# Pre-norm causal attention followed by a top-2 mixture-of-experts feed-forward layer

A Trainium2 kernel in Tile, and a series of changes to it. Each change is traced through the code, then its result is given.

The first phase loops over eight sequences: it normalizes and transposes `x`, runs causal softmax attention 128 rows at a time, routes every token to two of eight experts, and scatters the normalized rows into per-expert regions of `rows_h` in DRAM by indirect DMA. `plan_tiles` then turns the token counts into a table of up to `NS` = 71 row tiles, giving for each its first row in `rows_h` and its expert's offset in `w_all`. The second phase fetches one 128-row tile per table entry, runs that expert's gated network on the tensor, scalar and vector engines, and scatters the results into `rows_y`; the expert networks of the entries from `SURE` on sit under nested runtime `tc.If` blocks. The last phase computes the remaining shared-expert outputs and adds the weighted expert rows to the residual sums. Tile orders tile accesses with its own semaphores, and manual dependencies make the first fetch wait for every dispatched row.

## The reference

~~~python
import numpy as np
import jax
import jax.numpy as jnp
def _softmax(x, axis=-1):
    return jax.nn.softmax(x, axis=axis)
def _gelu(x):
    return jax.nn.gelu(x, approximate=True)
def _silu(x):
    return jax.nn.silu(x)
def _sigmoid(x):
    return jax.nn.sigmoid(x)
def _layernorm(x, axis=-1, eps=1e-05):
    m = jnp.mean(x, axis=axis, keepdims=True)
    v = jnp.var(x, axis=axis, keepdims=True)
    return (x - m) / jnp.sqrt(v + eps)
def _scatter_add(tgt, idx, src, axis=0):
    return tgt.at[idx].add(src)
def _segment_sum(src, seg, n):
    return jax.ops.segment_sum(src, seg, n)
kernel_name = 'mk_seq_preln_d1_jaxref_r4_f75eec'
def setup_inputs(seed: int=0):
    np.random.seed(seed)
    _w = jnp.asarray
    def _L0_attn_setup():
        import jax, jax.numpy as jnp
        import numpy as np
        D_IN = 256
        D_OUT = 256
        key = jax.random.key(seed)
        kx, kq, kk, kv = jax.random.split(key, 4)
        x = jax.random.normal(kx, (4, 512, D_IN), dtype=jnp.float32)
        s = 1.0 / np.sqrt(D_IN)
        Wq = jax.random.uniform(kq, (D_IN, D_OUT), jnp.float32, -s, s)
        Wk = jax.random.uniform(kk, (D_IN, D_OUT), jnp.float32, -s, s)
        Wv = jax.random.uniform(kv, (D_IN, D_OUT), jnp.float32, -s, s)
        return {'x': x, 'Wq': Wq, 'Wk': Wk, 'Wv': Wv}
    _L0_attn_in = _L0_attn_setup()
    def _L0_ffn_setup():
        import jax, jax.numpy as jnp
        import numpy as np
        B, S, H = (2, 512, 256)
        E_ROUTED = 8
        TOP_K = 2
        I = 512
        key = jax.random.key(seed)
        ks = jax.random.split(key, 9)
        s = 0.02
        return {'x': jax.random.normal(ks[0], (B, S, H), dtype=jnp.float32), 'shared_gate': jax.random.normal(ks[1], (I, H), dtype=jnp.float32) * s, 'shared_up': jax.random.normal(ks[2], (I, H), dtype=jnp.float32) * s, 'shared_down': jax.random.normal(ks[3], (H, I), dtype=jnp.float32) * s, 'gate_w': jax.random.normal(ks[4], (E_ROUTED, H, I), dtype=jnp.float32) * s, 'up_w': jax.random.normal(ks[5], (E_ROUTED, H, I), dtype=jnp.float32) * s, 'down_w': jax.random.normal(ks[6], (E_ROUTED, I, H), dtype=jnp.float32) * s, 'router_w': jax.random.normal(ks[7], (E_ROUTED, H), dtype=jnp.float32) * s, 'routing_bias': jnp.zeros((E_ROUTED,), dtype=jnp.float32)}
    _L0_ffn_in = _L0_ffn_setup()
    _d = {'L0_attn_x': _L0_attn_in['x'], 'L0_attn_Wq': _L0_attn_in['Wq'], 'L0_attn_Wk': _L0_attn_in['Wk'], 'L0_attn_Wv': _L0_attn_in['Wv'], 'L0_ffn_shared_gate': _L0_ffn_in['shared_gate'], 'L0_ffn_shared_up': _L0_ffn_in['shared_up'], 'L0_ffn_shared_down': _L0_ffn_in['shared_down'], 'L0_ffn_gate_w': _L0_ffn_in['gate_w'], 'L0_ffn_up_w': _L0_ffn_in['up_w'], 'L0_ffn_down_w': _L0_ffn_in['down_w'], 'L0_ffn_router_w': _L0_ffn_in['router_w'], 'L0_ffn_routing_bias': _L0_ffn_in['routing_bias']}
    _x0 = _d['L0_attn_x']
    _d['L0_attn_x'] = jax.random.normal(jax.random.fold_in(jax.random.key(seed), 1), (8, 512, 256), dtype=_x0.dtype)
    del _x0
    return _d
def reference(L0_attn_x, L0_attn_Wq, L0_attn_Wk, L0_attn_Wv, L0_ffn_shared_gate, L0_ffn_shared_up, L0_ffn_shared_down, L0_ffn_gate_w, L0_ffn_up_w, L0_ffn_down_w, L0_ffn_router_w, L0_ffn_routing_bias):
    def _L0_attn_ref(x, Wq, Wk, Wv):
        import jax, jax.numpy as jnp
        import numpy as np
        D_IN = 256
        D_OUT = 256
        n = x.shape[1]
        q = jnp.einsum('bnd,de->bne', x, Wq)
        k = jnp.einsum('bnd,de->bne', x, Wk)
        v = jnp.einsum('bnd,de->bne', x, Wv)
        scores = jnp.einsum('bqe,bke->bqk', q, k)
        causal = jnp.tril(jnp.ones((n, n), dtype=bool))
        scores = jnp.where(causal, scores, -jnp.inf)
        attn = jax.nn.softmax(scores / jnp.sqrt(jnp.float32(k.shape[-1])), axis=-1)
        return jnp.einsum('bqk,bke->bqe', attn, v)
    def _L0_ffn_ref(x, shared_gate, shared_up, shared_down, gate_w, up_w, down_w, router_w, routing_bias):
        import jax, jax.numpy as jnp
        import numpy as np
        B, S, H = (2, 512, 256)
        E_ROUTED = 8
        TOP_K = 2
        I = 512
        b, s, h = x.shape
        shared = jnp.einsum('bsi,hi->bsh', jax.nn.silu(jnp.einsum('bsh,ih->bsi', x, shared_gate)) * jnp.einsum('bsh,ih->bsi', x, shared_up), shared_down)
        logits = jnp.einsum('bsh,eh->bse', x, router_w) + routing_bias
        probs = jax.nn.sigmoid(logits)
        scores, indices = jax.lax.top_k(probs, TOP_K)
        scores = scores / jnp.sum(scores, axis=-1, keepdims=True)
        t = b * s
        xf = x.reshape(t, h)
        idx = indices.reshape(t, TOP_K)
        sc = scores.reshape(t, TOP_K)
        w = jnp.zeros((t, E_ROUTED), dtype=x.dtype)
        w = w.at[jnp.arange(t)[:, None], idx].add(sc)
        g = jax.nn.silu(jnp.einsum('th,ehi->tei', xf, gate_w))
        u = jnp.einsum('th,ehi->tei', xf, up_w)
        combined = jnp.einsum('tei,eih,te->th', g * u, down_w, w)
        return shared + combined.reshape(b, s, h)
    x = L0_attn_x
    x = x + _L0_attn_ref(_layernorm(x, axis=-1), L0_attn_Wq, L0_attn_Wk, L0_attn_Wv)
    x = x + _L0_ffn_ref(_layernorm(x, axis=-1), L0_ffn_shared_gate, L0_ffn_shared_up, L0_ffn_shared_down, L0_ffn_gate_w, L0_ffn_up_w, L0_ffn_down_w, L0_ffn_router_w, L0_ffn_routing_bias)
    return x
_drawn_inputs = setup_inputs
def setup_inputs(seed=0):
    import zlib
    import numpy as np
    out = dict(_drawn_inputs(seed))
    spreads = {'L0_ffn_routing_bias': (0.0, 0.8)}
    factors = {'L0_ffn_gate_w': 3.398,
     'L0_ffn_up_w': 3.355,
     'L0_ffn_down_w': 3.355,
     'L0_ffn_router_w': 3.923,
     'L0_ffn_shared_gate': 2.858,
     'L0_ffn_shared_up': 2.692,
     'L0_ffn_shared_down': 2.703}
    for name, (base, spread) in spreads.items():
        noise = np.random.default_rng([zlib.crc32(name.encode()), seed]).standard_normal(out[name].shape)
        drawn = base * np.exp(spread * noise) if base else spread * noise
        out[name] = jnp.asarray(drawn.astype(out[name].dtype))
    for name, factor in factors.items():
        out[name] = (out[name] * factor).astype(out[name].dtype)
    return out
~~~

## The kernel

This version passes the check below.

~~~python
from contextlib import ExitStack
import concourse.bass as bass
import concourse.tile as tile
from concourse import mybir
from concourse.bass import ds, ts
from concourse.masks import make_causal_mask, make_identity, make_upper_triangular
from concourse._compat import with_exitstack
F32 = mybir.dt.float32
I32 = mybir.dt.int32
AF = mybir.ActivationFunctionType
ALU = mybir.AluOpType
AX = mybir.AxisListType
PSUM = bass.MemoryType.PSUM
DRAM = bass.MemoryType.DRAM
P = 128
EPS = 1e-5
MASKED = -1e30
SYNC = mybir.DependencyInfo(mybir.DependencyClass.Sync, mybir.DependencyReason.DATA)
IN_TABLE = "the table's entries are worked out below from counts of tokens, and lie within these bounds for any counts"
@with_exitstack
def kernel_body(
    ctx: ExitStack,
    tc: tile.TileContext,
    x: bass.AP,
    wq: bass.AP,
    wk: bass.AP,
    wv: bass.AP,
    sh_gate: bass.AP,
    sh_up: bass.AP,
    sh_down: bass.AP,
    gate_w: bass.AP,
    up_w: bass.AP,
    down_w: bass.AP,
    router: bass.AP,
    r_bias: bass.AP,
    out: bass.AP,
):
    nc = tc.nc
    B, S, D = x.shape
    E, _, I = gate_w.shape
    TOP = 2
    NT = S // P
    ND = D // P
    NI = I // P
    NALL = B * NT
    T = B * S
    NS = (TOP * T + E * (P - 1)) // P
    OWN = T + P
    SPARE = NS - TOP * T // P
    MEAN = TOP * T // P + E // 2
    SURE = MEAN - 2
    ROWS = E * OWN + SPARE * P
    WE = 2 * ND * I + NI * D
    W = D + 2
    assert B == E, "each sequence's attention has one expert's weights loaded beside it"
    EARLY = B // 2
    LATE = range(EARLY, B - 1)
    RS = 1.0 / D ** 0.5
    assert D == 256, "the scale of the scores is a power of two, so it goes into a weight exactly"
    const = ctx.enter_context(tc.tile_pool(name="const", bufs=1))
    keep = ctx.enter_context(tc.tile_pool(name="keep", bufs=1))
    small = ctx.enter_context(tc.tile_pool(name="small", bufs=4))
    dram = ctx.enter_context(tc.tile_pool(name="dram", bufs=1, space=DRAM))
    ps_t = ctx.enter_context(tc.tile_pool(name="ps_t", bufs=2, space=PSUM))
    ps_m = ctx.enter_context(tc.tile_pool(name="ps_m", bufs=4, space=PSUM))
    ps_o = ctx.enter_context(tc.tile_pool(name="ps_o", bufs=2, space=PSUM))
    rows_h = dram.tile([ROWS, W], F32, tag="rows_h", name="rows_h")
    rows_y = dram.tile([TOP * T + P, D], F32, tag="rows_y", name="rows_y")
    x2_d = [dram.tile([P, NT, D], F32, tag=f"x2d{b}", name=f"x2d{b}") for b in range(B)]
    sh_d = {b: dram.tile([P, NT, D], F32, tag=f"shd{b}", name=f"shd{b}") for b in range(B) if b not in LATE}
    hT_d = {b: dram.tile([P, ND, S], F32, tag=f"hTd{b}", name=f"hTd{b}") for b in LATE}
    wv_sb = const.tile([P, ND, D], F32, tag="wv", name="wv_sb")
    w_qk = const.tile([P, ND, D], F32, tag="w_qk", name="w_qk")
    r_sb = const.tile([P, ND, E], F32, tag="router", name="r_sb")
    bias_sb = const.tile([P, E], F32, tag="bias", name="bias_sb")
    ident = const.tile([P, P], F32, tag="ident", name="ident")
    make_identity(nc, ident)
    causal = const.tile([P, P], F32, tag="causal", name="causal")
    make_causal_mask(nc, causal, MASKED)
    minus_half = const.tile([P, NT], F32, tag="mhalf", name="minus_half")
    nc.gpsimd.memset(minus_half, -0.5)
    before = const.tile([P, P], F32, tag="before", name="before")
    make_upper_triangular(nc, before, 1.0, diag=False)
    ones = const.tile([P, P], F32, tag="ones", name="ones")
    nc.gpsimd.memset(ones, 1.0)
    order = const.tile([P, NT, E], F32, tag="order", name="order")
    base = const.tile([P, NT, E], F32, tag="base", name="base")
    for e in range(E):
        nc.gpsimd.memset(order[:, :, e : e + 1], float(E - e))
        nc.gpsimd.memset(base[:, :, e : e + 1], float(e * OWN))
    steps = const.tile([P, NALL], F32, tag="steps", name="steps")
    nc.gpsimd.iota(steps, pattern=[[P, NALL]], base=0, channel_multiplier=0,
                   allow_small_or_imprecise_dtypes=True)
    slot_no = const.tile([P, NS], F32, tag="slot_no", name="slot_no")
    nc.gpsimd.iota(slot_no, pattern=[[1, NS]], base=0, channel_multiplier=0,
                   allow_small_or_imprecise_dtypes=True)
    places = const.tile([P, NALL], F32, tag="places", name="places")
    nc.gpsimd.iota(places, pattern=[[TOP * P, NALL]], base=0, channel_multiplier=TOP,
                   allow_small_or_imprecise_dtypes=True)
    zeros = const.tile([P, W], F32, tag="zeros", name="zeros")
    nc.gpsimd.memset(zeros, 0.0)
    nc.gpsimd.memset(zeros[:, D : D + 1], -1.0)
    nc.gpsimd.iota(zeros[:, D + 1 : W], pattern=[[0, 1]], base=TOP * T, channel_multiplier=1,
                   allow_small_or_imprecise_dtypes=True)
    ready = []
    w_all = keep.tile([P, E * WE], F32, tag="w_all", name="w_all")
    w_sh = keep.tile([P, WE], F32, tag="w_sh", name="w_sh")
    def load_expert(dst, g, u, d):
        gu = ND * I
        nc.sync.dma_start(out=dst[:, :gu].rearrange("p (c i) -> p c i", c=ND), in_=g.rearrange("(c p) i -> p c i", p=P))
        nc.sync.dma_start(out=dst[:, gu : 2 * gu].rearrange("p (c i) -> p c i", c=ND), in_=u.rearrange("(c p) i -> p c i", p=P))
        return nc.sync.dma_start(out=dst[:, 2 * gu :].rearrange("p (c h) -> p c h", c=NI), in_=d.rearrange("(c p) h -> p c h", p=P))
    run = keep.tile([P, NT + 1, E], F32, tag="run", name="run")
    nc.gpsimd.memset(run, 0.0)
    hots = [keep.tile([P, NALL, E], F32, tag=f"hot{r}", name=f"hot{r}") for r in range(TOP)]
    tops = [keep.tile([P, NALL], F32, tag=f"top{r}", name=f"top{r}") for r in range(TOP)]
    def stats_of(mv, src, c):
        st = small.tile([P, 6], F32, tag="bnst", name="bnst")
        nc.vector.bn_stats(out=st, in_=src)
        nc.vector.bn_aggr(out=mv[:, c, :], in_=st)
    def rstd_of(rstd, mv):
        n = rstd.shape[1]
        var = small.tile([P, n], F32, tag=f"var{n}", name="var")
        nc.vector.tensor_scalar_add(var, mv[..., 1], EPS)
        nc.gpsimd.tensor_tensor(out=rstd, in0=var, in1=minus_half[:, :n], op=ALU.pow)
    def lands(dma):
        dma = dma.ins
        tc.declare_no_dep(dma, group="dispatched", reason="every token and every blank has rows of its own")
        tc.add_to_no_dep_group("dispatched", dma)
        ready.append(dma)
    def plan_tiles(plan):
        pc = ps_o.tile([P, E], F32, tag="o", name="pc")
        nc.tensor.matmul(pc, lhsT=ones, rhs=run[:, NT, :], start=True, stop=True)
        count = plan.tile([P, E], F32, tag="count", name="count")
        nc.vector.tensor_copy(count, pc)
        blank = plan.tile([P, E], I32, tag="blank", name="blank")
        nc.vector.tensor_tensor(out=blank, in0=count, in1=base[:, 0, :], op=ALU.add)
        for e in range(E):
            row = nc.sync.value_load(blank[0:1, e : e + 1])
            row = nc.s_assert_within(row, e * OWN, e * OWN + T, skip_runtime_bounds_check_because=IN_TABLE)
            lands(nc.sync.dma_start(out=rows_h[ds(row, P), :], in_=zeros))
        more = plan.tile([P, E, NALL], F32, tag="more", name="more")
        nc.vector.tensor_tensor(
            out=more, in0=count.unsqueeze(2).to_broadcast([P, E, NALL]),
            in1=steps.unsqueeze(1).to_broadcast([P, E, NALL]), op=ALU.is_gt,
        )
        tiles = plan.tile([P, E], F32, tag="tiles", name="tiles")
        nc.vector.tensor_reduce(out=tiles, in_=more, axis=AX.X, op=ALU.add)
        ends = plan.tile([P, E], F32, tag="ends", name="ends")
        nc.vector.tensor_tensor_scan(ends, ones[:, :E], tiles, 0.0, ALU.mult, ALU.add)
        by_tile = [P, NS, E]
        past = plan.tile(by_tile, F32, tag="past", name="past")
        nc.vector.tensor_tensor(
            out=past, in0=ends.unsqueeze(1).to_broadcast(by_tile),
            in1=slot_no.unsqueeze(2).to_broadcast(by_tile), op=ALU.is_le,
        )
        whose = plan.tile([P, NS], F32, tag="whose", name="whose")
        nc.vector.tensor_reduce(out=whose, in_=past, axis=AX.X, op=ALU.add)
        nc.vector.tensor_tensor(out=past, in0=past, in1=tiles.unsqueeze(1).to_broadcast(by_tile), op=ALU.mult)
        first = plan.tile([P, NS], F32, tag="first", name="first")
        nc.vector.tensor_reduce(out=first, in_=past, axis=AX.X, op=ALU.add)
        nc.vector.tensor_tensor(out=first, in0=slot_no, in1=first, op=ALU.subtract)
        nc.vector.tensor_scalar(out=first, in0=first, scalar1=float(P), scalar2=None, op0=ALU.mult)
        table = plan.tile([P, 2, NS], I32, tag="table", name="table")
        nc.vector.scalar_tensor_tensor(
            out=table[:, 0, :], in0=whose, scalar=float(OWN), in1=first, op0=ALU.mult, op1=ALU.add
        )
        nc.vector.tensor_scalar(
            out=table[:, 1, :], in0=whose, scalar1=float(E - 1), scalar2=float(WE), op0=ALU.min, op1=ALU.mult
        )
        key = plan.tile([P, NS], F32, tag="key", name="key")
        nc.vector.tensor_scalar(
            out=key, in0=whose, scalar1=-1.0, scalar2=float(E), op0=ALU.mult, op1=ALU.add
        )
        used = plan.tile([P, 1], I32, tag="used", name="used")
        nc.vector.tensor_copy(used, ends[:, E - 1 : E])
        both = plan.tile([P, NALL], F32, tag="both", name="both")
        nc.vector.tensor_tensor(out=both, in0=tops[0], in1=tops[1], op=ALU.add)
        nc.vector.reciprocal(both, both)
        for r in range(TOP):
            nc.vector.tensor_tensor(out=tops[r], in0=tops[r], in1=both, op=ALU.mult)
        return table, key, used
    with ExitStack() as first, ExitStack() as inner:
        beside = first.enter_context(tc.tile_pool(name="beside", bufs=2, side="right"))
        work = inner.enter_context(tc.tile_pool(name="work", bufs=2))
        def fold_qk():
            turned, loaded = [], []
            for n, w in (("q", wq), ("k", wk)):
                t = beside.tile([P, ND, D], F32, tag="hT", name=f"w{n}", bufs=3)
                nc.scalar.dma_start(out=t, in_=w.rearrange("(c p) e -> p c e", p=P))
                loaded.append(t)
            nc.scalar.dma_start(out=wv_sb, in_=wv.rearrange("(c p) e -> p c e", p=P))
            nc.scalar.dma_start(out=r_sb, in_=router.rearrange("(c p) e -> p c e", p=P))
            nc.scalar.dma_start(out=bias_sb, in_=r_bias.to_broadcast([P, E]))
            for n, t in zip("qk", loaded):
                tT = work.tile([P, ND, D], F32, tag="qT", name=f"w{n}T")
                pt = ps_t.tile([P, ND, D], F32, tag="t", name="pt")
                for k in range(ND):
                    for c in range(ND):
                        nc.tensor.transpose(pt[:, k, ts(c, P)], t[:, c, ts(k, P)], ident)
                nc.scalar.copy(tT, pt)
                turned.append(tT)
            wqT, wkT = turned
            for c in range(ND):
                pm = ps_m.tile([P, D], F32, tag="m", name="pm")
                for k in range(ND):
                    nc.tensor.matmul(
                        pm, lhsT=wqT[:, k, ts(c, P)], rhs=wkT[:, k, :],
                        start=(k == 0), stop=(k == ND - 1),
                    )
                nc.scalar.activation(w_qk[:, c, :], pm, AF.Copy, scale=RS)
        def load_x(b):
            t = work.tile([P, NT, D], F32, tag="x", name=f"x{b}", bufs=3)
            last = nc.sync.dma_start(out=t, in_=x[b].rearrange("(c p) d -> p c d", p=P))
            return t, last.ins
        def normalize(row, xb, c, mv, rstd):
            nc.vector.tensor_scalar(
                out=row, in0=xb[:, c, :],
                scalar1=mv[:, c, 0:1], scalar2=rstd[:, c : c + 1],
                op0=ALU.subtract, op1=ALU.mult,
            )
        def turned(rows, dst):
            for k in range(ND):
                pt = ps_t.tile([P, S], F32, tag="t", name="pt")
                for c in range(NT):
                    nc.tensor.transpose(pt[:, ts(c, P)], rows[c][:, ts(k, P)], ident)
                nc.scalar.copy(dst[:, k, :], pt)
        def first_norm(xb):
            mv = small.tile([P, NT, 2], F32, tag="mv", name="mv")
            for c in range(NT):
                stats_of(mv, xb[:, c, :], c)
            rstd = small.tile([P, NT], F32, tag="rstd", name="rstd")
            rstd_of(rstd, mv)
            rows = [work.tile([P, D], F32, tag="xn", name="xn", bufs=4) for c in range(NT)]
            for c in range(NT):
                normalize(rows[c], xb, c, mv, rstd)
            xT = work.tile([P, ND, S], F32, tag="xT", name="xT")
            turned(rows, xT)
            return xT
        def project_q(xT):
            qT = work.tile([P, ND, S], F32, tag="qT", name="qT")
            for m in range(ND):
                pm = ps_m.tile([P, S], F32, tag="m", name="pm")
                for k in range(ND):
                    nc.tensor.matmul(
                        pm, lhsT=w_qk[:, k, ts(m, P)], rhs=xT[:, k, :],
                        start=(k == 0), stop=(k == ND - 1),
                    )
                nc.scalar.copy(qT[:, m, :], pm)
            return qT
        def project_v(xT):
            v = work.tile([P, NT, D], F32, tag="v", name="v")
            for c in range(NT):
                pm = ps_m.tile([P, D], F32, tag="m", name="pm")
                for k in range(ND):
                    nc.tensor.matmul(
                        pm, lhsT=xT[:, k, ts(c, P)], rhs=wv_sb[:, k, :],
                        start=(k == 0), stop=(k == ND - 1),
                    )
                nc.vector.tensor_copy(v[:, c, :], pm)
            return v
        def scores(i, qT, xT):
            n = (i + 1) * P
            sc = ps_m.tile([P, S], F32, tag="m", name="sc")
            for k in range(ND):
                nc.tensor.matmul(
                    sc[:, :n], lhsT=qT[:, k, ts(i, P)], rhs=xT[:, k, :n],
                    start=(k == 0), stop=(k == ND - 1),
                )
            nc.vector.tensor_tensor(out=sc[:, ts(i, P)], in0=sc[:, ts(i, P)], in1=causal, op=ALU.add)
            top = small.tile([P, 1], F32, tag="top", name="top")
            nc.vector.tensor_reduce(out=top, in_=sc[:, :n], axis=AX.X, op=ALU.max, negate=True)
            ex = work.tile([P, S], F32, tag="ex", name="ex")
            tot = small.tile([P, 1], F32, tag="tot", name="tot")
            nc.scalar.activation(ex[:, :n], sc[:, :n], AF.Exp, bias=top, accum_out=tot)
            inv = small.tile([P, 1], F32, tag="inv", name="inv")
            nc.vector.reciprocal(inv, tot)
            return ex, inv
        def attend(xb, i, ex, inv, v, mv, rstd, hn):
            n = (i + 1) * P
            pt = ps_t.tile([P, S], F32, tag="t", name="pt")
            for j in range(i + 1):
                nc.tensor.transpose(pt[:, ts(j, P)], ex[:, ts(j, P)], ident)
            exT = work.tile([P, S], F32, tag="exT", name="exT")
            nc.scalar.copy(exT[:, :n], pt[:, :n])
            av = ps_o.tile([P, D], F32, tag="o", name="av")
            for j in range(i + 1):
                mixed = nc.tensor.matmul(
                    av, lhsT=exT[:, ts(j, P)], rhs=v[:, j, :], start=(j == 0), stop=(j == i)
                )
            summed = nc.vector.scalar_tensor_tensor(
                out=xb[:, i, :], in0=av, scalar=inv, in1=xb[:, i, :], op0=ALU.mult, op1=ALU.add
            )
            stats_of(mv, xb[:, i, :], i)
            rstd_of(rstd[:, i : i + 1], mv[:, i : i + 1, :])
            if i:
                with tc.issue_after(summed.ins):
                    normalize(hn[:, i - 1, :D], xb, i - 1, mv, rstd)
            return mixed.ins
        def route(b, hT, hn):
            pl = ps_o.tile([P, NT, E], F32, tag="o", name="pl")
            for c in range(NT):
                for k in range(ND):
                    nc.tensor.matmul(
                        pl[:, c, :], lhsT=hT[:, k, ts(c, P)], rhs=r_sb[:, k, :],
                        start=(k == 0), stop=(k == ND - 1),
                    )
            wide = [P, NT, E]
            prob = small.tile(wide, F32, tag="prob", name="prob")
            nc.vector.tensor_tensor(out=prob, in0=pl, in1=bias_sb.unsqueeze(1).to_broadcast(wide), op=ALU.add)
            nc.scalar.activation(prob, prob, AF.Exp, scale=-1.0)
            nc.vector.tensor_scalar_add(prob, prob, 1.0)
            nc.vector.reciprocal(prob, prob)
            here = ts(b, NT)
            for r in range(TOP):
                top, hot = tops[r][:, here], hots[r][:, here, :]
                nc.vector.tensor_reduce(out=top, in_=prob, axis=AX.X, op=ALU.max)
                nc.vector.tensor_tensor(
                    out=hot, in0=prob, in1=top.unsqueeze(2).to_broadcast(wide), op=ALU.is_equal
                )
                nc.vector.tensor_tensor(out=hot, in0=hot, in1=order, op=ALU.mult)
                win = small.tile([P, NT], F32, tag="win", name="win")
                nc.vector.tensor_reduce(out=win, in_=hot, axis=AX.X, op=ALU.max)
                nc.vector.tensor_tensor(
                    out=hot, in0=order, in1=win.unsqueeze(2).to_broadcast(wide), op=ALU.is_equal
                )
                if r == 0:
                    nc.vector.tensor_copy(hn[:, :, D], win)
                    nc.vector.tensor_copy(hn[:, :, D + 1], places[:, here])
                    nc.vector.scalar_tensor_tensor(
                        out=prob, in0=hot, scalar=-2.0, in1=prob, op0=ALU.mult, op1=ALU.add
                    )
            mask = small.tile(wide, F32, tag="mask", name="mask")
            nc.vector.tensor_tensor(out=mask, in0=hots[0][:, here, :], in1=hots[1][:, here, :], op=ALU.add)
            if b:
                nc.vector.tensor_copy(run[:, 0, :], run[:, NT, :])
            for c in range(NT):
                nc.vector.tensor_tensor(out=run[:, c + 1, :], in0=run[:, c, :], in1=mask[:, c, :], op=ALU.add)
            pp = ps_o.tile(wide, F32, tag="o", name="pp")
            nc.tensor.matmul(pp, lhsT=before, rhs=mask, start=True, stop=False)
            nc.tensor.matmul(pp, lhsT=ones, rhs=run[:, :NT, :], start=False, stop=True)
            place = small.tile(wide, F32, tag="place", name="place")
            nc.vector.tensor_tensor(out=place, in0=pp, in1=base, op=ALU.add)
            at = small.tile([P, TOP, NT], I32, tag="at", name="at")
            for r in range(TOP):
                pick = small.tile(wide, F32, tag="pick", name="pick")
                nc.vector.tensor_tensor(out=pick, in0=place, in1=hots[r][:, here, :], op=ALU.mult)
                slot = small.tile([P, NT], F32, tag="slot", name="slot")
                nc.vector.tensor_reduce(out=slot, in_=pick, axis=AX.X, op=ALU.add)
                nc.vector.tensor_copy(at[:, r, :], slot)
            return at
        def dispatch(at, hn):
            for c in range(NT):
                for r in range(TOP):
                    lands(nc.gpsimd.indirect_dma_start(
                        out=rows_h[:, :], out_offset=bass.IndirectOffsetOnAxis(ap=at[:, r, c : c + 1], axis=0),
                        in_=hn[:, c, :], in_offset=None,
                    ))
        def shared_beside(b, half, hT):
            n = S // 2
            at = ds(half * n, n)
            gu = ND * I
            hid = beside.tile([P, NI, n], F32, tag="hid", name="hid", bufs=1)
            for m in range(NI):
                pg = ps_m.tile([P, 2, n], F32, tag="m", name="pg")
                for w in range(2):
                    for k in range(ND):
                        nc.tensor.matmul(
                            pg[:, w, :], lhsT=w_sh[:, ds(w * gu + k * I + m * P, P)], rhs=hT[:, k, at],
                            start=(k == 0), stop=(k == ND - 1),
                        )
                sg = beside.tile([P, n], F32, tag="sg", name="sg")
                nc.scalar.activation(sg, pg[:, 0, :], AF.Tanh, scale=0.5)
                nc.vector.scalar_tensor_tensor(
                    out=sg, in0=sg, scalar=1.0, in1=pg[:, 0, :], op0=ALU.add, op1=ALU.mult
                )
                nc.vector.tensor_tensor(out=hid[:, m, :], in0=pg[:, 1, :], in1=sg, op=ALU.mult)
            for j in range(n // P):
                po = ps_o.tile([P, D], F32, tag="o", name="po")
                for m in range(NI):
                    nc.tensor.matmul(
                        po, lhsT=hid[:, m, ts(j, P)], rhs=w_sh[:, ds(2 * gu + m * D, D)],
                        start=(m == 0), stop=(m == NI - 1),
                    )
                sh = beside.tile([P, D], F32, tag="sh", name="sh")
                nc.scalar.activation(sh, po, AF.Copy, scale=0.5)
                nc.sync.dma_start(out=sh_d[b][:, half * (n // P) + j, :], in_=sh)
        xb, _ = load_x(0)
        fold_qk()
        nxt, queued = load_x(1)
        xT = first_norm(xb)
        v = project_v(xT)
        qT = project_q(xT)
        with tc.issue_after(queued):
            queued = load_expert(w_sh, sh_gate, sh_up, sh_down).ins
        waiting = []
        sc = scores(0, qT, xT)
        for b in range(B):
            ahead_x = None
            if b + 2 < B:
                with tc.issue_after(queued):
                    ahead_x, queued = load_x(b + 2)
            ahead_T = first_norm(nxt) if b + 1 < B else None
            with tc.issue_after(queued):
                queued = load_expert(w_all[:, ts(b, WE)], gate_w[b], up_w[b], down_w[b]).ins
            if b == 1:
                for s in range(SPARE):
                    with tc.issue_after(queued):
                        ready.append(nc.sync.dma_start(out=rows_h[ds(E * OWN + s * P, P), :], in_=zeros).ins)
            mv = small.tile([P, NT, 2], F32, tag="mv2", name="mv2")
            rstd = small.tile([P, NT], F32, tag="rstd2", name="rstd2")
            hn = beside.tile([P, NT, W], F32, tag="hn", name="hn")
            for i in range(NT):
                if i + 1 < NT:
                    ahead = scores(i + 1, qT, xT)
                elif ahead_T is not None:
                    qT = project_q(ahead_T)
                    ahead = scores(0, qT, ahead_T)
                mixed = attend(xb, i, *sc, v, mv, rstd, hn)
                sc = ahead
            if ahead_T is not None:
                with tc.issue_after(mixed):
                    v = project_v(ahead_T)
            nc.sync.dma_start(out=x2_d[b], in_=xb)
            hT = beside.tile([P, ND, S], F32, tag="hT", name="hT", bufs=3)
            normalize(hn[:, NT - 1, :D], xb, NT - 1, mv, rstd)
            turned([hn[:, c, :D] for c in range(NT)], hT)
            dispatch(route(b, hT, hn), hn)
            if b in LATE:
                nc.sync.dma_start(out=hT_d[b], in_=hT)
            else:
                waiting += [(b, 0, hT), (b, 1, hT)]
            if b + 1 < B:
                shared_beside(*waiting.pop(0))
                xb, nxt, xT = nxt, ahead_x, ahead_T
        inner.close()
        table, key, used = plan_tiles(ctx.enter_context(tc.tile_pool(name="plan", bufs=1, reuse_waits="tile")))
        while waiting:
            shared_beside(*waiting.pop(0))
    sums = ctx.enter_context(tc.tile_pool(name="sums", bufs=1, side="right", reuse_waits="tile"))
    gu = ND * I
    total = {}
    hT_late = {}
    def bring(b):
        total[b] = sums.tile([P, NT, D], F32, tag=f"total{b}", name=f"total{b}")
        nc.sync.dma_start(out=total[b], in_=x2_d[b])
        if b in LATE:
            if b - EARLY < 2:
                bring_hT(b)
        else:
            sh = sums.tile([P, NT, D], F32, tag="shl", name="shl")
            nc.sync.dma_start(out=sh, in_=sh_d[b])
            nc.vector.tensor_tensor(out=total[b], in0=total[b], in1=sh, op=ALU.add)
    def bring_hT(b):
        hT_late[b] = sums.tile([P, ND, S], F32, tag="hTl", name="hTl", bufs=2)
        nc.sync.dma_start(out=hT_late[b], in_=hT_d[b])
    with tc.tile_pool(name="routed", bufs=2, reuse_waits="tile") as routed:
        last = []
        def fetch(t):
            row = nc.sync.value_load(table[0:1, 0, t : t + 1])
            row = nc.s_assert_within(row, 0, ROWS - P, skip_runtime_bounds_check_because=IN_TABLE)
            h = routed.tile([P, W], F32, tag="h", name="h", bufs=5)
            dma = nc.sync.dma_start(out=h, in_=rows_h[ds(row, P), :])
            if t == 0:
                for other in ready:
                    tc.add_manual_dep(dma.ins, other.name, SYNC, reason="every dispatched row")
            return dma.ins, h
        def turn(h, hT=None):
            pt = ps_t.tile([P, D], F32, tag="t", name="pt")
            for k in range(ND):
                nc.tensor.transpose(pt[:, ts(k, P)], h[:, ts(k, P)], ident)
            if hT is None:
                hT = routed.tile([P, D], F32, tag="hTt", name="hTt")
            nc.scalar.copy(hT, pt)
            return hT
        def expert_up(t, hT):
            w = nc.tensor.value_load(table[0:1, 1, t : t + 1])
            w = nc.s_assert_within(w, 0, (E - 1) * WE, skip_runtime_bounds_check_because=IN_TABLE)
            pg = ps_m.tile([P, I], F32, tag="m", name="pg")
            pu = ps_m.tile([P, I], F32, tag="m", name="pu")
            for dst, off in ((pg, 0), (pu, gu)):
                for k in range(ND):
                    nc.tensor.matmul(
                        dst, lhsT=hT[:, ts(k, P)], rhs=w_all[:, ds(w + (off + k * I), I)],
                        start=(k == 0), stop=(k == ND - 1),
                    )
            sg = routed.tile([P, I], F32, tag="sgt", name="sgt")
            nc.scalar.activation(sg, pg, AF.Silu)
            hid = routed.tile([P, I], F32, tag="hidt", name="hidt")
            nc.vector.tensor_tensor(out=hid, in0=pu, in1=sg, op=ALU.mult)
            return w, hid
        def place_of(t, h, to=None):
            if to is None:
                to = routed.tile([P, 1], I32, tag="to", name="to", bufs=4)
            nc.vector.scalar_tensor_tensor(
                out=to, in0=h[:, D : D + 1], scalar=key[:, t : t + 1], in1=h[:, D + 1 : W],
                op0=ALU.is_equal, op1=ALU.add,
            )
            return to
        def turn_hidden(hid, hidT=None):
            pt = ps_t.tile([P, I], F32, tag="t", name="pt")
            for m in range(NI):
                nc.tensor.transpose(pt[:, ts(m, P)], hid[:, ts(m, P)], ident)
            if hidT is None:
                hidT = routed.tile([P, I], F32, tag="hidT", name="hidT")
            nc.vector.tensor_copy(hidT, pt)
            return hidT
        def expert_down(to, w, hidT):
            po = ps_o.tile([P, D], F32, tag="o", name="po")
            for m in range(NI):
                nc.tensor.matmul(
                    po, lhsT=hidT[:, ts(m, P)], rhs=w_all[:, ds(w + (2 * gu + m * D), D)],
                    start=(m == 0), stop=(m == NI - 1),
                )
            y = routed.tile([P, D], F32, tag="y", name="y", bufs=3)
            nc.scalar.copy(y, po)
            nc.gpsimd.indirect_dma_start(
                out=rows_y[:, :], out_offset=bass.IndirectOffsetOnAxis(ap=to[:, 0:1], axis=0),
                in_=y, in_offset=None,
            )
        AHEAD = 3
        opening, h = fetch(0)
        rows = [h]
        with tc.issue_after(opening):
            rows += [fetch(t)[1] for t in range(1, AHEAD)]
        hT = turn(rows[0])
        pending = None
        kept_T, kept_hidT, kept_to = [
            {t: routed.tile(shape, dt, tag=f"{n}{t}", name=f"{n}{t}", bufs=1) for t in range(SURE - 1, MEAN + 1)}
            for n, shape, dt in (("kT", [P, D], F32), ("khidT", [P, I], F32), ("kto", [P, 1], I32))
        ]
        for t in range(SURE):
            if t + AHEAD <= MEAN:
                with tc.issue_after(opening):
                    rows.append(fetch(t + AHEAD)[1])
            if t % 8 == 7:
                with tc.issue_after(opening):
                    bring(t // 8)
            w, hid = expert_up(t, hT)
            to = place_of(t, rows[t], kept_to.get(t))
            hT = turn(rows[t + 1], kept_T.get(t + 1))
            if pending is not None:
                expert_down(*pending)
            pending = (to, w, turn_hidden(hid, kept_hidT.get(t)))
        for t in range(SURE, MEAN + 1):
            place_of(t, rows[t], kept_to[t])
        tiles = nc.values_load(
            used[0:1, 0:1], min_val=TOP * T // P, max_val=NS, skip_runtime_bounds_check_because=IN_TABLE
        )
        def go_on(t, pending):
            with tc.If(tiles > t) as another:
                now, hT = pending, kept_T[t]
                for s in range(t, NS if t == MEAN else t + 1):
                    if MEAN <= s < NS - 1:
                        rows.append(fetch(s + 1)[1])
                    w, hid = expert_up(s, hT)
                    to = kept_to[s] if s <= MEAN else place_of(s, rows[s])
                    if s + 1 < NS:
                        hT = turn(rows[s + 1], kept_T.get(s + 1))
                    expert_down(*now)
                    now = (to, w, turn_hidden(hid, kept_hidT.get(s)))
                if t < MEAN:
                    go_on(t + 1, now)
                else:
                    expert_down(*now)
            with another.Else():
                expert_down(*pending)
        go_on(SURE, pending)
    final = ctx.enter_context(tc.tile_pool(name="final", bufs=2, reuse_waits="tile"))
    def hidden(b):
        if b not in hT_late:
            bring_hT(b)
        hT = hT_late[b]
        hid = final.tile([P, NI, S], F32, tag="hidl", name="hidl")
        for m in range(NI):
            pg = ps_m.tile([P, S], F32, tag="m", name="pg")
            pu = ps_m.tile([P, S], F32, tag="m", name="pu")
            for dst, off in ((pg, 0), (pu, gu)):
                for k in range(ND):
                    nc.tensor.matmul(
                        dst, lhsT=w_sh[:, ds(off + k * I + m * P, P)], rhs=hT[:, k, :],
                        start=(k == 0), stop=(k == ND - 1),
                    )
            sg = final.tile([P, S], F32, tag="sgl", name="sgl")
            nc.scalar.activation(sg, pg, AF.Silu)
            nc.vector.tensor_tensor(out=hid[:, m, :], in0=pu, in1=sg, op=ALU.mult)
        return hid
    done = [b for b in range(B) if b not in LATE]
    each = -(-len(done) * NT // (len(LATE) - 1))
    early = [(b, c) for b in done for c in range(NT)]
    line = []
    for j, b in enumerate(LATE):
        line += [(b, c) for c in range(NT)]
        if j + 1 < len(LATE):
            line += early[j * each : (j + 1) * each]
    YL = 8
    loaded = {}
    def load_y(i):
        if i < len(line):
            b, c = line[i]
            n = b * NT + c
            loaded[i] = final.tile([P, TOP, D], F32, tag="yl", name="yl", bufs=YL)
            nc.sync.dma_start(
                out=loaded[i], in_=rows_y[ds(n * TOP * P, TOP * P), :].rearrange("(p s) d -> p s d", s=TOP)
            )
    def store(b, c):
        nc.sync.dma_start(out=out[b, ts(c, P), :], in_=total[b][:, c, :])
    def add_y(i):
        b, c = line[i]
        n = b * NT + c
        for r in range(TOP):
            nc.vector.scalar_tensor_tensor(
                out=total[b][:, c, :], in0=loaded[i][:, TOP - 1 - r, :], scalar=tops[r][:, n : n + 1],
                in1=total[b][:, c, :], op0=ALU.mult, op1=ALU.add,
            )
        load_y(i + YL)
        if b not in LATE:
            store(b, c)
    def down(b, hid):
        for c in range(NT):
            po = ps_o.tile([P, D], F32, tag="o", name="po")
            for m in range(NI):
                nc.tensor.matmul(
                    po, lhsT=hid[:, m, ts(c, P)], rhs=w_sh[:, ds(2 * gu + m * D, D)],
                    start=(m == 0), stop=(m == NI - 1),
                )
            nc.vector.tensor_tensor(out=total[b][:, c, :], in0=po, in1=total[b][:, c, :], op=ALU.add)
            store(b, c)
    hid = hidden(LATE[0])
    for i in range(YL):
        load_y(i)
    at = 0
    for j, b in enumerate(LATE):
        for _ in range(NT):
            add_y(at)
            at += 1
        ahead = hidden(b + 1) if b + 1 in LATE else None
        down(b, hid)
        while at < len(line) and line[at][0] not in LATE:
            add_y(at)
            at += 1
        hid = ahead
def kernel(**inputs):
    import numpy as _np
    import concourse.bacc as _bacc
    import concourse.tile as _tile
    from concourse import mybir as _mybir
    from concourse.bass_utils import run_bass_kernel_spmd as _run
    given = {k: _np.asarray(v) for k, v in inputs.items()}
    laid = {
        "x": given["L0_attn_x"],
        "wq": given["L0_attn_Wq"],
        "wk": given["L0_attn_Wk"],
        "wv": given["L0_attn_Wv"],
        "sh_gate": given["L0_ffn_shared_gate"].T,
        "sh_up": given["L0_ffn_shared_up"].T,
        "sh_down": given["L0_ffn_shared_down"].T,
        "gate_w": given["L0_ffn_gate_w"],
        "up_w": given["L0_ffn_up_w"],
        "down_w": given["L0_ffn_down_w"],
        "router": given["L0_ffn_router_w"].T,
        "r_bias": given["L0_ffn_routing_bias"].reshape(1, -1),
    }
    nc = _bacc.Bacc("TRN2", target_bir_lowering=False, num_devices=1)
    arrays, args = {}, []
    for name, a in laid.items():
        a = _np.ascontiguousarray(a)
        arrays[f"in_{name}_dram"] = a
        args.append(nc.dram_tensor(f"in_{name}_dram", a.shape, _mybir.dt.from_np(a.dtype), kind="ExternalInput").ap())
    out = nc.dram_tensor("out_0_dram", given["L0_attn_x"].shape, F32, kind="ExternalOutput").ap()
    with _tile.TileContext(nc) as tc:
        kernel_body(tc, *args, out)
    r = _run(nc, [arrays], core_ids=[0])
    return r.results[0]["out_0_dram"]
~~~

## The check

Each version is built for the chip and then run in the instruction-level simulator with its race detector on. The run must end, and the outputs must be finite and agree with the reference within bounds. A version can fail by a data race (a PSUM bank conflict among them), a semaphore race, a deadlock, NaN or inf, wrong values, a read of memory that it has not written, or a refusal by the build. The simulator fills memory that was never written with NaN and refuses most reads of bytes that still belong to an earlier tile. Tile gives a tile its slot at its first write; tiles of one tag take their slots in the order in which the code first writes them, while other ready work may be reordered; a deadlock over slots is found when the kernel is built.

## Change 1, to the kernel above

~~~diff
--- before.py
+++ after.py
@@ -459,7 +459,7 @@
         def fetch(t):
             row = nc.sync.value_load(table[0:1, 0, t : t + 1])
             row = nc.s_assert_within(row, 0, ROWS - P, skip_runtime_bounds_check_because=IN_TABLE)
-            h = routed.tile([P, W], F32, tag="h", name="h", bufs=5)
+            h = routed.tile([P, W], F32, tag="h", name="h", bufs=6)
             dma = nc.sync.dma_start(out=h, in_=rows_h[ds(row, P), :])
             if t == 0:
                 for other in ready:
~~~

The change raises the `bufs` of tag `h` in `fetch` from 5 to 6, so six row tiles can be held at once. Two things are to be checked: whether the tiles that `fetch(s + 1)` writes inside the innermost `tc.If` take slots whose earlier readers all stand before the `If`, and whether `routed` with one more `[P, W]` slot fits in SBUF beside `w_all`, `plan` and `sums`.

`NS` is 71, `MEAN` 68 and `SURE` 66. Three fetches ahead of the loop and one in each of its 66 iterations write rows 0 to 68; the guard `MEAN <= s < NS - 1` leaves rows 69 and 70 to the innermost block. A row tile has two readers, `turn` and `place_of`. With six slots, the tiles in front of row 69 are rows 63 to 68. Rows 63 to 65 have both readers in iterations 62 to 65. Row 66 is turned in iteration 65, and `place_of` reads rows 66 to 68 just ahead of `values_load`. Only the `turn` of rows 67 and 68 stands inside an `If`, so four slots are free for two tiles.

A `[P, W]` slot is 1,032 bytes per partition, 1,056 after rounding to 32. `routed` now takes 36,288 bytes: 6,336 for `h`, 12,544 for the kept tiles and `to`, 17,408 for the rest. `final` opens after `routed` closes, beside the same `const`, `keep`, `small`, `plan` and `sums`, and takes 36,864 bytes in the kernel above. The smaller pool therefore fits.

Verdict: it passes the check.

Result: the version passed the check.

## Change 2, to the kernel above

This one passes the check and is taken as given; a later change starts from it.

~~~diff
--- before.py
+++ after.py
@@ -9,6 +9,7 @@
 I32 = mybir.dt.int32
 AF = mybir.ActivationFunctionType
 ALU = mybir.AluOpType
+ET = mybir.EngineType
 AX = mybir.AxisListType
 PSUM = bass.MemoryType.PSUM
 DRAM = bass.MemoryType.DRAM
~~~

## Change 3, on top of change 2

~~~diff
--- before.py
+++ after.py
@@ -48,8 +48,7 @@
     NS = (TOP * T + E * (P - 1)) // P
     OWN = T + P
     SPARE = NS - TOP * T // P
-    MEAN = TOP * T // P + E // 2
-    SURE = MEAN - 2
+    SURE = TOP * T // P
     ROWS = E * OWN + SPARE * P
     WE = 2 * ND * I + NI * D
     W = D + 2
@@ -460,7 +459,10 @@
         def fetch(t):
             row = nc.sync.value_load(table[0:1, 0, t : t + 1])
             row = nc.s_assert_within(row, 0, ROWS - P, skip_runtime_bounds_check_because=IN_TABLE)
-            h = routed.tile([P, W], F32, tag="h", name="h", bufs=5)
+            if t < SURE:
+                h = routed.tile([P, W], F32, tag="h", name="h", bufs=4)
+            else:
+                h = routed.tile([P, W], F32, tag=f"h{t}", name="h", bufs=1)
             dma = nc.sync.dma_start(out=h, in_=rows_h[ds(row, P), :])
             if t == 0:
                 for other in ready:
@@ -490,20 +492,18 @@
             hid = routed.tile([P, I], F32, tag="hidt", name="hidt")
             nc.vector.tensor_tensor(out=hid, in0=pu, in1=sg, op=ALU.mult)
             return w, hid
-        def place_of(t, h, to=None):
-            if to is None:
-                to = routed.tile([P, 1], I32, tag="to", name="to", bufs=4)
+        def place_of(t, h):
+            to = routed.tile([P, 1], I32, tag="to", name="to", bufs=4)
             nc.vector.scalar_tensor_tensor(
                 out=to, in0=h[:, D : D + 1], scalar=key[:, t : t + 1], in1=h[:, D + 1 : W],
                 op0=ALU.is_equal, op1=ALU.add,
             )
             return to
-        def turn_hidden(hid, hidT=None):
+        def turn_hidden(hid):
             pt = ps_t.tile([P, I], F32, tag="t", name="pt")
             for m in range(NI):
                 nc.tensor.transpose(pt[:, ts(m, P)], hid[:, ts(m, P)], ident)
-            if hidT is None:
-                hidT = routed.tile([P, I], F32, tag="hidT", name="hidT")
+            hidT = routed.tile([P, I], F32, tag="hidT", name="hidT")
             nc.vector.tensor_copy(hidT, pt)
             return hidT
         def expert_down(to, w, hidT):
@@ -526,47 +526,39 @@
             rows += [fetch(t)[1] for t in range(1, AHEAD)]
         hT = turn(rows[0])
         pending = None
-        kept_T, kept_hidT, kept_to = [
-            {t: routed.tile(shape, dt, tag=f"{n}{t}", name=f"{n}{t}", bufs=1) for t in range(SURE - 1, MEAN + 1)}
-            for n, shape, dt in (("kT", [P, D], F32), ("khidT", [P, I], F32), ("kto", [P, 1], I32))
-        ]
         for t in range(SURE):
-            if t + AHEAD <= MEAN:
+            if t + AHEAD < NS:
                 with tc.issue_after(opening):
                     rows.append(fetch(t + AHEAD)[1])
             if t % 8 == 7:
                 with tc.issue_after(opening):
                     bring(t // 8)
             w, hid = expert_up(t, hT)
-            to = place_of(t, rows[t], kept_to.get(t))
-            hT = turn(rows[t + 1], kept_T.get(t + 1))
+            to = place_of(t, rows[t])
+            hT = turn(rows[t + 1])
             if pending is not None:
                 expert_down(*pending)
-            pending = (to, w, turn_hidden(hid, kept_hidT.get(t)))
-        for t in range(SURE, MEAN + 1):
-            place_of(t, rows[t], kept_to[t])
+            pending = (to, w, turn_hidden(hid))
+        for t in range(SURE + AHEAD, NS):
+            rows.append(fetch(t)[1])
         tiles = nc.values_load(
-            used[0:1, 0:1], min_val=TOP * T // P, max_val=NS, skip_runtime_bounds_check_because=IN_TABLE
+            used[0:1, 0:1], engines=(ET.Pool, ET.Activation, ET.PE, ET.DVE), min_val=TOP * T // P, max_val=NS, skip_runtime_bounds_check_because=IN_TABLE
         )
-        def go_on(t, pending):
+        def go_on(t, hT, pending):
             with tc.If(tiles > t) as another:
-                now, hT = pending, kept_T[t]
-                for s in range(t, NS if t == MEAN else t + 1):
-                    if MEAN <= s < NS - 1:
-                        rows.append(fetch(s + 1)[1])
-                    w, hid = expert_up(s, hT)
-                    to = kept_to[s] if s <= MEAN else place_of(s, rows[s])
-                    if s + 1 < NS:
-                        hT = turn(rows[s + 1], kept_T.get(s + 1))
-                    expert_down(*now)
-                    now = (to, w, turn_hidden(hid, kept_hidT.get(s)))
-                if t < MEAN:
-                    go_on(t + 1, now)
+                w, hid = expert_up(t, hT)
+                to = place_of(t, rows[t])
+                if t + 1 < NS:
+                    hT = turn(rows[t + 1])
+                expert_down(*pending)
+                now = (to, w, turn_hidden(hid))
+                if t + 1 < NS:
+                    go_on(t + 1, hT, now)
                 else:
                     expert_down(*now)
             with another.Else():
                 expert_down(*pending)
-        go_on(SURE, pending)
+        go_on(SURE, hT, pending)
     final = ctx.enter_context(tc.tile_pool(name="final", bufs=2, reuse_waits="tile"))
     def hidden(b):
         if b not in hT_late:
~~~

The change fetches all `NS` row tiles unconditionally, nests one `tc.If` per slot from a lower `SURE`, drops the kept tiles, and names four engines in `values_load`. Two things are to be checked: whether rotating `hTt`, `hidT` and `to` slots written under nested `If`s are released correctly on every path, and whether every instruction inside the `If` and `Else` bodies runs on a named engine.

Tag `hTt` has the pool's two slots, and `SURE` is 64. Iteration 63 writes row 64's tile, whose reader `expert_up(t, hT)` is inside `tc.If(tiles > t)` for t = 64. That body writes row 65's tile into the slot row 63 has left, and its reader is inside the nested block for t = 65. The nested body calls `turn(rows[t + 1])` for row 66.

A block is scheduled as one unit, and a tile's release depends on all its accessors. Row 64's slot comes back only after block 64 ends, and block 64 contains block 65. Row 65's slot comes back only after block 65 ends. Block 65 needs a slot for row 66 while two of two are held, so it waits on its own end. `hidT`, also with two slots, is caught in the same block by tiles 63 and 64, but `turn` precedes `turn_hidden` there. `to`, with four slots, would run out too.

The bodies use only `nc.tensor`, `nc.scalar`, `nc.vector` and `nc.gpsimd`, all named in `engines`. That place holds; the `hTt` circle deadlocks the build.

Verdict: it deadlocks.

Result: the version deadlocked.

~~~text
DeadlockException: Deadlock detected!
Tile hTt_5668 (needed by I-5650, BassTileConditionalBlock from kernel.py::548) is waiting for a slot of tag 'hTt' (without tag= or offset=, a tile's tag is its name) of pool 'routed' (bufs=2); all of that tag's slots are held by hTt_5572, hTt_5631.
If the tiles on a line above must be live at the same time, raise bufs= for their tag or give some of them another tag.
  line 664, in kernel: with _tile.TileContext(nc) as tc:
~~~

## Change 4, to the kernel above

~~~diff
--- before.py
+++ after.py
@@ -47,8 +47,7 @@
     NS = (TOP * T + E * (P - 1)) // P
     OWN = T + P
     SPARE = NS - TOP * T // P
-    MEAN = TOP * T // P + E // 2
-    SURE = MEAN - 2
+    SURE = TOP * T // P + E // 2
     ROWS = E * OWN + SPARE * P
     WE = 2 * ND * I + NI * D
     W = D + 2
@@ -459,18 +458,17 @@
         def fetch(t):
             row = nc.sync.value_load(table[0:1, 0, t : t + 1])
             row = nc.s_assert_within(row, 0, ROWS - P, skip_runtime_bounds_check_because=IN_TABLE)
-            h = routed.tile([P, W], F32, tag="h", name="h", bufs=5)
+            h = routed.tile([P, W], F32, tag="h", name="h", bufs=4)
             dma = nc.sync.dma_start(out=h, in_=rows_h[ds(row, P), :])
             if t == 0:
                 for other in ready:
                     tc.add_manual_dep(dma.ins, other.name, SYNC, reason="every dispatched row")
             return dma.ins, h
-        def turn(h, hT=None):
+        def turn(h):
             pt = ps_t.tile([P, D], F32, tag="t", name="pt")
             for k in range(ND):
                 nc.tensor.transpose(pt[:, ts(k, P)], h[:, ts(k, P)], ident)
-            if hT is None:
-                hT = routed.tile([P, D], F32, tag="hTt", name="hTt")
+            hT = routed.tile([P, D], F32, tag="hTt", name="hTt")
             nc.scalar.copy(hT, pt)
             return hT
         def expert_up(t, hT):
@@ -489,20 +487,18 @@
             hid = routed.tile([P, I], F32, tag="hidt", name="hidt")
             nc.vector.tensor_tensor(out=hid, in0=pu, in1=sg, op=ALU.mult)
             return w, hid
-        def place_of(t, h, to=None):
-            if to is None:
-                to = routed.tile([P, 1], I32, tag="to", name="to", bufs=4)
+        def place_of(t, h):
+            to = routed.tile([P, 1], I32, tag="to", name="to", bufs=4)
             nc.vector.scalar_tensor_tensor(
                 out=to, in0=h[:, D : D + 1], scalar=key[:, t : t + 1], in1=h[:, D + 1 : W],
                 op0=ALU.is_equal, op1=ALU.add,
             )
             return to
-        def turn_hidden(hid, hidT=None):
+        def turn_hidden(hid):
             pt = ps_t.tile([P, I], F32, tag="t", name="pt")
             for m in range(NI):
                 nc.tensor.transpose(pt[:, ts(m, P)], hid[:, ts(m, P)], ident)
-            if hidT is None:
-                hidT = routed.tile([P, I], F32, tag="hidT", name="hidT")
+            hidT = routed.tile([P, I], F32, tag="hidT", name="hidT")
             nc.vector.tensor_copy(hidT, pt)
             return hidT
         def expert_down(to, w, hidT):
@@ -525,47 +521,30 @@
             rows += [fetch(t)[1] for t in range(1, AHEAD)]
         hT = turn(rows[0])
         pending = None
-        kept_T, kept_hidT, kept_to = [
-            {t: routed.tile(shape, dt, tag=f"{n}{t}", name=f"{n}{t}", bufs=1) for t in range(SURE - 1, MEAN + 1)}
-            for n, shape, dt in (("kT", [P, D], F32), ("khidT", [P, I], F32), ("kto", [P, 1], I32))
-        ]
         for t in range(SURE):
-            if t + AHEAD <= MEAN:
+            if t + AHEAD < SURE:
                 with tc.issue_after(opening):
                     rows.append(fetch(t + AHEAD)[1])
             if t % 8 == 7:
                 with tc.issue_after(opening):
                     bring(t // 8)
             w, hid = expert_up(t, hT)
-            to = place_of(t, rows[t], kept_to.get(t))
-            hT = turn(rows[t + 1], kept_T.get(t + 1))
+            to = place_of(t, rows[t])
+            if t + 1 < SURE:
+                hT = turn(rows[t + 1])
             if pending is not None:
                 expert_down(*pending)
-            pending = (to, w, turn_hidden(hid, kept_hidT.get(t)))
-        for t in range(SURE, MEAN + 1):
-            place_of(t, rows[t], kept_to[t])
+            pending = (to, w, turn_hidden(hid))
+        expert_down(*pending)
         tiles = nc.values_load(
             used[0:1, 0:1], min_val=TOP * T // P, max_val=NS, skip_runtime_bounds_check_because=IN_TABLE
         )
-        def go_on(t, pending):
-            with tc.If(tiles > t) as another:
-                now, hT = pending, kept_T[t]
-                for s in range(t, NS if t == MEAN else t + 1):
-                    if MEAN <= s < NS - 1:
-                        rows.append(fetch(s + 1)[1])
-                    w, hid = expert_up(s, hT)
-                    to = kept_to[s] if s <= MEAN else place_of(s, rows[s])
-                    if s + 1 < NS:
-                        hT = turn(rows[s + 1], kept_T.get(s + 1))
-                    expert_down(*now)
-                    now = (to, w, turn_hidden(hid, kept_hidT.get(s)))
-                if t < MEAN:
-                    go_on(t + 1, now)
-                else:
-                    expert_down(*now)
-            with another.Else():
-                expert_down(*pending)
-        go_on(SURE, pending)
+        with tc.If(tiles > SURE):
+            for t in range(SURE, NS):
+                rows.append(fetch(t)[1])
+            for t in range(SURE, NS):
+                w, hid = expert_up(t, turn(rows[t]))
+                expert_down(place_of(t, rows[t]), w, turn_hidden(hid))
     final = ctx.enter_context(tc.tile_pool(name="final", bufs=2, reuse_waits="tile"))
     def hidden(b):
         if b not in hT_late:
~~~

The change runs `SURE = TOP * T // P + E // 2` slots unconditionally, finishes `pending`, and puts the remaining slots under one `tc.If` without an `Else`. Two things are to be checked: whether the four `h` slots hold all rows fetched together inside the `If` without a circular wait, and whether slots between `used` and `SURE` read written `rows_h` rows and scatter only to the spare rows of `rows_y`.

`NS` is 71 and `SURE` 68, so the `If` fetches rows 68, 69 and 70. The last four `h` tiles before it are rows 64 to 67; `turn(rows[67])` is in iteration 66 and `place_of(67, ...)` in iteration 67, so all four slots come free without the block, for three tiles. `hTt` and `hidT` carry three tiles through two slots there, but each tile is read within its own step, before the third is written. `expert_down(*pending)` ahead of the `If` leaves no tile of `routed` held across its edge.

For a slot t at or past `used`, every expert satisfies `is_le`, so `whose` is 8 and the row is 8 × 4,224 + (t − used) × 128. `used` is at least 64 and, ahead of the `If`, t is at most 67, so at most the fourth of seven zeroed spare blocks is read there; inside the `If`, `used` is at least 69 and t at most 70, so at most the second is. Those writes are in `ready`, which `fetch(0)` waits for, and later fetches stand behind it on `nc.sync`, by `tc.issue_after(opening)` or, inside the `If`, by the `h` slots they reuse; the Trainium skill (DMA: Bandwidth & Descriptors) states that the issuing sequencer waits before dispatch. `key` is 0 and column `D` is -1, so `to` is 8,192 + p, inside the 8,320 rows and past every token's row.

Verdict: it passes the check.

Result: the version passed the check.

## Change 5, on top of change 4

~~~diff
--- before.py
+++ after.py
@@ -47,7 +47,8 @@
     NS = (TOP * T + E * (P - 1)) // P
     OWN = T + P
     SPARE = NS - TOP * T // P
-    SURE = TOP * T // P + E // 2
+    MEAN = TOP * T // P + E // 2
+    SURE = MEAN - 2
     ROWS = E * OWN + SPARE * P
     WE = 2 * ND * I + NI * D
     W = D + 2
@@ -458,17 +459,18 @@
         def fetch(t):
             row = nc.sync.value_load(table[0:1, 0, t : t + 1])
             row = nc.s_assert_within(row, 0, ROWS - P, skip_runtime_bounds_check_because=IN_TABLE)
-            h = routed.tile([P, W], F32, tag="h", name="h", bufs=4)
+            h = routed.tile([P, W], F32, tag="h", name="h", bufs=5)
             dma = nc.sync.dma_start(out=h, in_=rows_h[ds(row, P), :])
             if t == 0:
                 for other in ready:
                     tc.add_manual_dep(dma.ins, other.name, SYNC, reason="every dispatched row")
             return dma.ins, h
-        def turn(h):
+        def turn(h, hT=None):
             pt = ps_t.tile([P, D], F32, tag="t", name="pt")
             for k in range(ND):
                 nc.tensor.transpose(pt[:, ts(k, P)], h[:, ts(k, P)], ident)
-            hT = routed.tile([P, D], F32, tag="hTt", name="hTt")
+            if hT is None:
+                hT = routed.tile([P, D], F32, tag="hTt", name="hTt")
             nc.scalar.copy(hT, pt)
             return hT
         def expert_up(t, hT):
@@ -487,8 +489,9 @@
             hid = routed.tile([P, I], F32, tag="hidt", name="hidt")
             nc.vector.tensor_tensor(out=hid, in0=pu, in1=sg, op=ALU.mult)
             return w, hid
-        def place_of(t, h):
-            to = routed.tile([P, 1], I32, tag="to", name="to", bufs=4)
+        def place_of(t, h, to=None):
+            if to is None:
+                to = routed.tile([P, 1], I32, tag="to", name="to", bufs=4)
             nc.vector.scalar_tensor_tensor(
                 out=to, in0=h[:, D : D + 1], scalar=key[:, t : t + 1], in1=h[:, D + 1 : W],
                 op0=ALU.is_equal, op1=ALU.add,
@@ -521,8 +524,8 @@
             rows += [fetch(t)[1] for t in range(1, AHEAD)]
         hT = turn(rows[0])
         pending = None
-        for t in range(SURE):
-            if t + AHEAD < SURE:
+        for t in range(NS):
+            if t + AHEAD < NS:
                 with tc.issue_after(opening):
                     rows.append(fetch(t + AHEAD)[1])
             if t % 8 == 7:
@@ -530,21 +533,12 @@
                     bring(t // 8)
             w, hid = expert_up(t, hT)
             to = place_of(t, rows[t])
-            if t + 1 < SURE:
+            if t + 1 < NS:
                 hT = turn(rows[t + 1])
             if pending is not None:
                 expert_down(*pending)
             pending = (to, w, turn_hidden(hid))
         expert_down(*pending)
-        tiles = nc.values_load(
-            used[0:1, 0:1], min_val=TOP * T // P, max_val=NS, skip_runtime_bounds_check_because=IN_TABLE
-        )
-        with tc.If(tiles > SURE):
-            for t in range(SURE, NS):
-                rows.append(fetch(t)[1])
-            for t in range(SURE, NS):
-                w, hid = expert_up(t, turn(rows[t]))
-                expert_down(place_of(t, rows[t]), w, turn_hidden(hid))
     final = ctx.enter_context(tc.tile_pool(name="final", bufs=2, reuse_waits="tile"))
     def hidden(b):
         if b not in hT_late:
~~~

The change removes `values_load` and the `tc.If`, runs all `NS` slots in one unconditional loop, and gives tag `h` five slots. Two things are to be checked: whether every slot from `used` to `NS - 1` reads zeroed `rows_h` rows and scatters only past row `TOP * T` of `rows_y`, and whether `bring(t // 8)` is called exactly once for each `b` below `B` over the longer loop.

`used` is the sum over eight experts of their token counts divided by 128 and rounded up; the counts sum to 8,192, so it lies between 64 and 71. For t from `used` to 70, `whose` is 8, and `first` is (t − used) × 128 with t − used at most 6. The rows start between 33,792 and 34,560, within the seven blocks that the `b == 1` loop fills from `zeros`, and the last start equals `ROWS - P`. The weight offset is capped at 7 × 3,072 by `ALU.min`. Column `D` holds -1 and `key` is 0, so `is_equal` gives 0 and `to` is 8,192 + p: rows 8,192 to 8,319 of `rows_y`, which `load_y` never reads.

The loop runs t = 0 to 70. `t % 8 == 7` holds at 7, 15, and so on to 63, giving `bring(0)` to `bring(7)` once each; the next value, 71, is outside the range. `fetch(t + AHEAD)` stops at row 70, and with five `h` slots it takes the slot of row t − 2, whose `place_of` stands two iterations earlier.

Verdict: it passes the check.

Result: the version passed the check.

## Change 6, on top of change 5

~~~diff
--- before.py
+++ after.py
@@ -9,6 +9,7 @@
 I32 = mybir.dt.int32
 AF = mybir.ActivationFunctionType
 ALU = mybir.AluOpType
+ET = mybir.EngineType
 AX = mybir.AxisListType
 PSUM = bass.MemoryType.PSUM
 DRAM = bass.MemoryType.DRAM
@@ -47,8 +48,7 @@
     NS = (TOP * T + E * (P - 1)) // P
     OWN = T + P
     SPARE = NS - TOP * T // P
-    MEAN = TOP * T // P + E // 2
-    SURE = MEAN - 2
+    SURE = TOP * T // P
     ROWS = E * OWN + SPARE * P
     WE = 2 * ND * I + NI * D
     W = D + 2
@@ -459,18 +459,20 @@
         def fetch(t):
             row = nc.sync.value_load(table[0:1, 0, t : t + 1])
             row = nc.s_assert_within(row, 0, ROWS - P, skip_runtime_bounds_check_because=IN_TABLE)
-            h = routed.tile([P, W], F32, tag="h", name="h", bufs=5)
+            if t < SURE:
+                h = routed.tile([P, W], F32, tag="h", name="h", bufs=4)
+            else:
+                h = routed.tile([P, W], F32, tag=f"h{t}", name="h", bufs=1)
             dma = nc.sync.dma_start(out=h, in_=rows_h[ds(row, P), :])
             if t == 0:
                 for other in ready:
                     tc.add_manual_dep(dma.ins, other.name, SYNC, reason="every dispatched row")
             return dma.ins, h
-        def turn(h, hT=None):
+        def turn(h):
             pt = ps_t.tile([P, D], F32, tag="t", name="pt")
             for k in range(ND):
                 nc.tensor.transpose(pt[:, ts(k, P)], h[:, ts(k, P)], ident)
-            if hT is None:
-                hT = routed.tile([P, D], F32, tag="hTt", name="hTt")
+            hT = routed.tile([P, D], F32, tag="hTt", name="hTt")
             nc.scalar.copy(hT, pt)
             return hT
         def expert_up(t, hT):
@@ -489,9 +491,8 @@
             hid = routed.tile([P, I], F32, tag="hidt", name="hidt")
             nc.vector.tensor_tensor(out=hid, in0=pu, in1=sg, op=ALU.mult)
             return w, hid
-        def place_of(t, h, to=None):
-            if to is None:
-                to = routed.tile([P, 1], I32, tag="to", name="to", bufs=4)
+        def place_of(t, h):
+            to = routed.tile([P, 1], I32, tag="to", name="to", bufs=4)
             nc.vector.scalar_tensor_tensor(
                 out=to, in0=h[:, D : D + 1], scalar=key[:, t : t + 1], in1=h[:, D + 1 : W],
                 op0=ALU.is_equal, op1=ALU.add,
~~~

The change lowers `SURE`, removes `MEAN`, gives row tiles from `SURE` on their own `h{t}` tags beside four `h` slots, and drops optional arguments of `turn` and `place_of`. Two things are to be checked: whether each `fetch(t + AHEAD)` below `SURE` reuses an `h` slot whose readers were all issued earlier, and whether no remaining code uses `MEAN` or passes a dropped argument.

Rows 0 to 63 share four `h` slots. In iteration t, `fetch(t + AHEAD)` writes row t + 3 into the slot of row t − 1. That row's readers are `turn`, issued in iteration t − 2 or ahead of the loop, and `place_of`, issued in iteration t − 1. Both stand before the fetch in the code, and neither needs anything the fetch produces, so the slot comes free. At t = 0, row 3 takes the fourth unused slot. Rows 64 to 70 have seven tags with one tile each and reuse nothing. The eleven slots take 11 × 1,056 = 11,616 bytes per partition. `routed` then comes to 29,152 bytes beside 174,976 in the other open pools, under the 208 KiB that the Trainium skill (SBUF — State Buffer) gives as usable.

In the version it starts from, `MEAN` appears only in its definition and in `SURE = MEAN - 2`; both lines are replaced. The loop runs over `range(NS)`, so `SURE` now serves only the test in `fetch`. The calls left are `turn(rows[0])`, `turn(rows[t + 1])` and `place_of(t, rows[t])`, none with a dropped argument.

Verdict: it passes the check.

Result: the version passed the check.
